# A change to a kernel

A Trainium2 kernel in raw Bass. Each change is traced through the code before it is run; then its result is given, and at the end why.

## The inputs

The reference program's inputs, by name, type and shape:

~~~text
x: float32 [16, 512, 512]
ctx_1024: float32 [16, 512, 512]
mask_Bx1xSxS2_fk1: float32 [16, 1, 512, 512]
L0_xattn_Wq: float32 [512, 1024]
L0_xattn_bq: float32 [1024]
L0_xattn_Wk: float32 [512, 1024]
L0_xattn_bk: float32 [1024]
L0_xattn_Wv: float32 [512, 1024]
L0_xattn_bv: float32 [1024]
L0_xattn_Wo: float32 [1024, 512]
L0_xattn_bo: float32 [512]
L0_xattn_gamma: float32 [512]
L0_xattn_beta: float32 [512]
~~~

## The kernel

This version passes the check below. Parts that the changes do not touch are left out, as marked.

~~~python
from contextlib import ExitStack
import concourse.bass as bass
from concourse import mybir
F32 = mybir.dt.float32
F32R = mybir.dt.float32r
ALU = mybir.AluOpType
ACT = mybir.ActivationFunctionType
P = 128
B, S, D = 16, 512, 512
H, DH = 16, 64
GROUPS = 2
GH = H // GROUPS
GW = GH * DH
PAIRS = GH // 2
QT, KT, DT = S // P, S // P, D // P
SCORE_SCALE = 1.0 / 8.0
LN_EPS = 1e-05
# ... lines 18 to 30 stand in the diff
    return [(name[0], int(name[1]), part) for part in parts]
SCHEDULE = [
    (some("O0", 0, 1, 2) + some("O1", 0, 1, 2) + some("O2", 0) + some("O0", 3) + some("O1", 3) + some("O2", 1),
# ... lines 34 to 43 left out
PARTS = {}
for _slot, (_parts, _counts) in enumerate(SCHEDULE):
    assert sum(_counts) == len(_parts)
    for _step, _count in enumerate(_counts):
        PARTS[_slot, _step], _parts = _parts[:_count], _parts[_count:]
LN_STEPS = {
    (1, 4): ("stats", 0), (1, 6): ("stats", 1), (2, 0): ("aggregate", 0), (2, 1): ("stats", 2), (2, 2): ("aggregate", 1),
# ... lines 51 to 64 stand in the diff
        def sb(name, shape, dt=F32):
            return ctx.enter_context(nc.sbuf_tensor(name, shape, dt))
        def ps(name, shape):
            return ctx.enter_context(nc.psum_tensor(name, shape, F32))
        def sem(name):
            return ctx.enter_context(nc.semaphore(name))
        partial = nc.dram_tensor("partial", (B, S, D), F32, kind="Internal").ap()
        w_hi = {w: sb(f"w{w}_hi", [P, DT, GW], F32R) for w in "qkv"}
        w_lo = {w: sb(f"w{w}_lo", [P, DT, GW], F32R) for w in "qkv"}
        w_hi["o"] = sb("wo_hi", [P, PAIRS, D], F32R)
        w_lo["o"] = sb("wo_lo", [P, PAIRS, D], F32R)
# ... lines 76 to 79 left out
        mask_sb = sb("mask_sb", [P, QT, S])
        acc = sb("acc", [P, QT, D])
        raw = sb("raw", [P, RAW_SLOTS, D])
        probs = sb("probs", [P, 2, QT, S])
        pT_hi = sb("pT_hi", [P, KT, S], F32R)
        pT_lo = sb("pT_lo", [P, KT, S], F32R)
        ctxT_hi = sb("ctxT_hi", [P, PAIRS, S], F32R)
        ctxT_lo = sb("ctxT_lo", [P, PAIRS, S], F32R)
        ctxT = sb("ctxT", [P, S])
        gamma_b, beta_b, bo_b = sb("gamma_b", [P, D]), sb("beta_b", [P, D]), sb("bo_b", [P, D])
        ident = sb("ident", [P, P])
# ... lines 91 to 96 stand in the diff
        score_ps = ps("score_ps", [P, SCORE_BANKS, S])
# ... lines 98 to 107 stand in the diff
        acc_in = [sem(f"acc_in{q}") for q in range(QT)]
        stored = [sem(f"stored{q}") for q in range(QT)]
# ... lines 110 to 119 stand in the diff
        max_negated = sem("max_negated")
        exp_done = sem("exp_done")
# ... lines 122 to 131 left out
        out_ready = sem("out_ready")
        acc_added = sem("acc_added")
# ... lines 134 to 138 left out
        centered = sem("centered")
        normed = sem("normed")
# ... lines 141 to 176 stand in the diff
            view = v_sb[:, tile, :].rearrange("p (j a e) -> p j a e", a=4, e=DH)
            return view[:, :, 1:3, :] if half else view[:, :, 0:4:3, :]
# ... lines 179 to 189 stand in the diff
                src, t = (x, j) if j < QT else (c, j - QT)
# ... lines 191 to 197 stand in the diff
            def load_mask(n, b, q):
                if not (isinstance(n, int) and n == 0):
                    sp.wait_ge(masked, (n * GH - 1) * QT + q + 1 + SCORE_BANKS)
                sp.dma_start(mask_sb[:, q, :], mask[b, 0, q * P:(q + 1) * P, :]).then_inc(mask_in[q], DMA)
            def load_acc(g, it, b, q):
                if not (isinstance(it, int) and it == 0):
                    sp.wait_ge(stored[q], it * DMA)
                src = (x, partial)[g]
                sp.dma_start(acc[:, q, :], src[b, q * P:(q + 1) * P, :]).then_inc(acc_in[q], DMA)
            def store(g, it, b, q):
                if g == 0:
                    sp.wait_ge(acc_added, out_no(it, q))
                else:
# ... lines 211 to 267 stand in the diff
        def _(pe):
            def three_products(bank, lhs, rhs, tile, is_first, is_last):
                nc.tensor.matmul(bank, lhs(0, tile), rhs(0, tile), start=is_first, stop=False)
                nc.tensor.matmul(bank, lhs(1, tile), rhs(0, tile), start=False, stop=False)
                return nc.tensor.matmul(bank, lhs(0, tile), rhs(1, tile), start=False, stop=is_last)
            def fill(n, kind, k, part, free):
# ... lines 274 to 279 stand in the diff
                    pe.wait_ge(raw_in[j % RAW_SLOTS], (n * (ROW_TILES // RAW_SLOTS) + j // RAW_SLOTS + 1) * DMA)
                    for t in range(DT):
                        mm = nc.tensor.transpose(bank[:, t * P:(t + 1) * P], raw[:, j % RAW_SLOTS, t * P:(t + 1) * P],
                                                 ident[:, :])
# ... lines 284 to 296 stand in the diff
                    if is_last:
                        mm.then_inc(v_ready, 1)
                else:
                    if k == 0:
                        pe.wait_ge(ctx_split, n * PAIRS + part + 1)
                    mm = three_products(bank, lambda a, t: (ctxT_hi, ctxT_lo)[a][:, t, k * P:(k + 1) * P],
                                        lambda r, t: (w_hi, w_lo)[r]["o"][:, t, :], part, is_first, is_last)
                    if is_last:
                        mm.then_inc(out_ready, 1)
# ... lines 306 to 312 stand in the diff
                qs = q_stack[:, par, ab, q * P:(q + 1) * P]
                nc.tensor.matmul(bank, qs, k_twice[:, par, ab, 0, :], start=True, stop=False)
                nc.tensor.matmul(bank, qs, k_twice[:, par, ab, 1, :], start=False, stop=True).then_inc(s_ready, 1)
            def transposes(it, h, t):
                if t == 0:
                    pe.wait_ge(p_ready, (it * GH + h + 1) * QT)
                pe.wait_ge(pT_split, (it * GH + h) * KT + t + 1)
                for q in range(QT):
                    mm = nc.tensor.transpose(pT_ps[:, t % PT_BANKS, q * P:(q + 1) * P],
                                             probs[:, h % 2, q, t * P:(t + 1) * P], ident[:, :])
# ... lines 323 to 329 stand in the diff
                v = v_sb[:, t, h * P:(h + 1) * P]
                nc.tensor.matmul(ctx_ps[:, :], v, pT_hi[:, t, :], start=(t == 0), stop=False)
                mm = nc.tensor.matmul(ctx_ps[:, :], v, pT_lo[:, t, :], start=False, stop=(t == KT - 1))
# ... lines 333 to 358 stand in the diff
                    for step in range(8):
                        if step < 4:
# ... lines 361 to 386 stand in the diff
                    nc.scalar.activation(columns_of(kind, 0, k), bank.rearrange("p (t s) -> p t s", t=DT),
                                         ACT.Copy).then_inc(tile_hi, 1)
                elif kind == "V":
                    act.wait_ge(v_ready, n * KT + k + 1)
# ... lines 391 to 406 stand in the diff
                    nc.scalar.activation(probs[:, h % 2, q, :], probs[:, h % 2, q, :], ACT.Exp,
                                         bias=neg_max[:, h % 2, q:q + 1],
                                         accum_out=row_sum[:, h % 2, q:q + 1]).then_inc(exp_done, 1)
            def transposed_hi(it, h, t):
                act.wait_ge(t_ready, (it * GH + h) * KT + t + 1)
                nc.scalar.activation(pT_hi[:, t, :], pT_ps[:, t % PT_BANKS, :], ACT.Copy).then_inc(pT_hi_done, 1)
            def cross(it, h):
                act.wait_ge(pv_ready, it * GH + h + 1)
                if h % 2 == 0 and not (isinstance(it, int) and it == 0 and h == 0):
# ... lines 416 to 436 stand in the diff
                            transposed_hi(it, slot, step)
# ... lines 438 to 456 stand in the diff
                if h == 0:
                    dve.wait_ge(mask_in[q], (n + 1) * DMA)
                wait_alone(dve, s_ready, (n * GH + h) * QT + q + 1)
                nc.vector.tensor_tensor_reduce(
                    out=probs[:, h % 2, q, :], in0=score_ps[:, q % SCORE_BANKS, :], in1=mask_sb[:, q, :],
                    scale=SCORE_SCALE, scalar=-3.0e38, op0=ALU.mult, op1=ALU.max,
                    accum_out=row_max[:, h % 2, q:q + 1]).then_inc(masked, 1)
            def invert_sums(n, h, half):
                dve.wait_ge(exp_done, (n * GH + h) * QT + 2 * half + 2)
                cols = slice(2 * half, 2 * half + 2)
                nc.vector.reciprocal(inv_sum[:, h % 2, cols], row_sum[:, h % 2, cols]).then_inc(sum_inverted, 1)
            def transposed_lo(it, h, t):
# ... lines 469 to 505 stand in the diff
                n = it - B
                if operation == "stats":
                    dve.wait_ge(acc_added, out_no(it, q))
                    nc.vector.bn_stats(stats[:, q, :], acc[:, q, :]).then_inc(stats_done, 1)
                elif operation == "aggregate":
                    wait_alone(dve, stats_done, n * QT + q + 1)
                    nc.vector.bn_aggr(moments[:, q, :], stats[:, q, :]).then_inc(moments_done, 1)
                elif operation == "center":
                    dve.wait_ge(moments_done, n * QT + q + 1)
                    nc.vector.scalar_tensor_tensor(
                        out=acc[:, q, :], in0=acc[:, q, :], scalar=moments[:, q, 0:1], in1=gamma_b[:, :],
                        op0=ALU.subtract, op1=ALU.mult).then_inc(centered, 1)
                else:
                    dve.wait_ge(rstd_done, n + 1)
                    dve.wait_ge(centered, n * QT + q + 1)
# ... lines 521 to 572 stand in the diff
            nc.gpsimd.memset(eps4[:, :], LN_EPS).then_inc(consts_set, 1)
            nc.gpsimd.memset(half4[:, :], -0.5).then_inc(consts_set, 1)
            pool.wait_ge(consts_set, 3)
            nc.gpsimd.affine_select(out=ident[:, :], in_=ident[:, :], compare_op=ALU.not_equal, fill=1.0, base=0,
                                    pattern=[[-1, P]], channel_multiplier=1).then_inc(consts_set, 1)
            def negate_max(n, h, half):
                wait_alone(pool, masked, (n * GH + h) * QT + 2 * half + 2 + SCORE_BANKS)
                cols = slice(2 * half, 2 * half + 2)
                nc.gpsimd.tensor_scalar(neg_max[:, h % 2, cols], row_max[:, h % 2, cols], -1.0, 1.0, ALU.mult,
                                        ALU.mult).then_inc(max_negated, 1)
            def normalize(n, h, half):
                wait_alone(pool, sum_inverted, (n * GH + h) * 2 + half + 1)
                for q in (2 * half, 2 * half + 1):
                    nc.gpsimd.tensor_scalar(probs[:, h % 2, q, :], probs[:, h % 2, q, :], inv_sum[:, h % 2, q:q + 1],
                                            1.0, ALU.mult, ALU.mult).then_inc(p_ready, 1)
            def split_context(it, p):
                i = it * PAIRS + p + 1
                if p == 0 and not (isinstance(it, int) and it == 0):
                    pool.wait_ge(out_ready, out_no(it - 1, QT - 1))
                wait_alone(pool, ctx_added, it * GH + 2 * p + 2 + CTX_BANKS)
                nc.gpsimd.tensor_scalar(ctxT_hi[:, p, :], ctxT[:, :], 1.0, 1.0, ALU.mult,
                                        ALU.mult).then_inc(ctx_hi_done, 1)
                pool.wait_ge(ctx_hi_done, i)
                nc.gpsimd.tensor_tensor(ctxT_lo[:, p, :], ctxT[:, :], ctxT_hi[:, p, :],
                                        ALU.subtract).then_inc(ctx_split, 1)
            def add_bo(it, q):
                pool.wait_ge(acc_in[q], (it + 1) * DMA)
                nc.gpsimd.tensor_tensor(acc[:, q, :], acc[:, q, :], bo_b[:, :], ALU.add).then_inc(bo_added, 1)
            def inverse_deviation(it):
                n = it - B
                pool.wait_ge(moments_done, (n + 1) * QT)
# ... lines 604 to 640 stand in the diff
    import numpy as _np
    import concourse.bacc as _bacc
# ... lines 643 to 650 left out
    args.append(nc.dram_tensor("out_0", (B, S, D), F32, kind="ExternalOutput").ap())
# ... lines 652 to 654 left out
~~~

## The check

Each version is built for the chip and then run in the instruction-level simulator with its race detector on. The run must end, and the outputs must be finite and agree with the reference within bounds. A version can fail by a data race, a semaphore race, a deadlock, NaN or inf, wrong values, a read of memory that it has not written, or a refusal by the build. The simulator fills memory that was never written with NaN and refuses most reads of bytes that still belong to an earlier tile.

## Change 1, to the kernel above

~~~diff
--- before.py
+++ after.py
@@ -18,13 +18,14 @@
 RAW_SLOTS = 4
 ROW_TILES = QT + KT
 SPLIT_TILES = ROW_TILES + KT
+LAST = GROUPS * B - 1
 DMA = 16
 SCORE_BANKS, PT_BANKS, CTX_BANKS = 2, 2, 1
 FILL_PARTS = {"Q": DT, "K": DT, "V": DT, "O": PAIRS, "X": 1, "C": 1}
 FILL_BANKS = 3
 FILL_BANK = dict(zip(
     "O0 O1 O2 Q2 K2 O3 Q3 X0 K3 X1 X2 X3 C0 C1 Q0 C2 C3 K0 V0 Q1 K1 V1 V2 V3".split(),
-    (2, 1, 0, 2, 1, 0, 2, 1, 0, 2, 1, 0, 2, 1, 0, 1, 2, 1, 0, 2, 1, 2, 1, 0)))
+    (1, 2, 0, 2, 1, 0, 2, 1, 0, 2, 1, 0, 2, 1, 0, 2, 1, 2, 0, 1, 2, 1, 2, 0)))
 def whole(*names):
     return [(name[0], int(name[1]), part) for name in names for part in range(FILL_PARTS[name[0]])]
 def some(name, *parts):
@@ -51,14 +52,22 @@
     (2, 5): ("center", 0), (2, 6): ("stats", 3), (2, 7): ("center", 1), (3, 0): ("aggregate", 2),
     (3, 1): ("aggregate", 3), (5, 5): ("center", 2), (5, 6): ("center", 3),
     (7, 0): ("scale", 0), (7, 1): ("scale", 1), (7, 2): ("scale", 2), (7, 3): ("scale", 3)}
-PROLOGUE_FILLS = [("X", t) for t in range(QT)] + [("C", t) for t in range(KT)] + \
-    [("Q", 0), ("K", 0), ("Q", 1), ("K", 1)] + [("V", t) for t in range(KT)]
+PROLOGUE_FILLS = [("X", t) for t in range(QT)] + [("Q", 0), ("Q", 1)] + [("C", t) for t in range(KT)] + \
+    [("K", 0), ("K", 1)] + [("V", t) for t in range(KT)]
 def is_ahead(kind, k):
     return kind in "XCV" or (kind in "KQ" and k < 2)
-def parts_of(slot, step, first, last):
-    return [p for p in PARTS[slot, step] if not (p[0] == "O" and first) and not (is_ahead(p[0], p[1]) and last)]
-def fills(slot, step, first, last):
-    return [(kind, k) for kind, k, part in parts_of(slot, step, first, last) if part == FILL_PARTS[kind] - 1]
+def parts_of(slot, step, start, end):
+    return [p for p in PARTS[slot, step] if not (p[0] == "O" and start) and not (is_ahead(p[0], p[1]) and end)]
+def fills(slot, step, start, end):
+    return [(kind, k) for kind, k, part in parts_of(slot, step, start, end) if part == FILL_PARTS[kind] - 1]
+WEIGHT_ORDER = ("qkvo", "vqko")
+WEIGHTS_AT = {(1, 7): ("v", 0), (2, 5): ("v", 1), (3, 0): ("q", 0), (3, 5): ("q", 1), (4, 0): ("k", 0), (4, 5): ("k", 1)}
+OUT_WEIGHTS_AT = {(4, 4): ("o", 0), (5, 4): ("o", 1)}
+def weights_at(g, slot, step, first, last):
+    table = WEIGHTS_AT if last and g < GROUPS - 1 else OUT_WEIGHTS_AT if first and g > 0 else {}
+    return [table[slot, step]] if (slot, step) in table else []
+def weight_no(g, w, half):
+    return 8 * g + 2 * WEIGHT_ORDER[g].index(w) + half + 1
 def cross_attention(nc, x, c, mask, wq, bq, wk, bk, wv, bv, wo, bo, gamma, beta, out):
     ctx = ExitStack()
     with ctx:
@@ -91,6 +100,7 @@
         bias_col = {n: sb(f"b{n}_col", [P, GROUPS * PAIRS]) for n in "qkv"}
         row_max, neg_max = sb("row_max", [P, 2, QT]), sb("neg_max", [P, 2, QT])
         row_sum, inv_sum = sb("row_sum", [P, 2, QT]), sb("inv_sum", [P, 2, QT])
+        w_stage = sb("w_stage", [P, DT // 2, GW])
         stats, moments = sb("stats", [P, QT, 6]), sb("moments", [P, QT, 2])
         eps4, half4 = sb("eps4", [P, QT]), sb("half4", [P, QT])
         var_eps, rstd = sb("var_eps", [P, QT]), sb("rstd", [P, QT])
@@ -98,10 +108,11 @@
         pT_ps = ps("pT_ps", [P, PT_BANKS, S])
         ctx_ps = ps("ctx_ps", [P, S])
         fill_ps = ps("fill_ps", [P, FILL_BANKS, S])
-        consts_in = sem("consts_in")
+        bias_in = sem("bias_in")
+        rows_in = sem("rows_in")
         consts_set = sem("consts_set")
-        w_in = {w: sem(f"w_in_{w}") for w in "qkvo"}
-        w_hi_done = sem("w_hi_done")
+        w_in = [sem(f"w_in{i}") for i in range(5)]
+        w_rounded = sem("w_rounded")
         w_split = sem("w_split")
         raw_in = [sem(f"raw_in{r}") for r in range(RAW_SLOTS)]
         mask_in = [sem(f"mask_in{q}") for q in range(QT)]
@@ -110,10 +121,10 @@
         x_ready = sem("x_ready")
         v_ready = sem("v_ready")
         tile_hi = sem("tile_hi")
-        tile_split = sem("tile_split")
-        qk_ready = sem("qk_ready")
-        qk_hi = sem("qk_hi")
-        qk_lo = sem("qk_lo")
+        tile_lo = sem("tile_lo")
+        qk_ready = {w: sem(f"{w}_ready") for w in "QK"}
+        qk_hi = {w: sem(f"{w}_hi") for w in "QK"}
+        qk_lo = {w: sem(f"{w}_lo") for w in "QK"}
         k_dup = [[sem(f"k_dup{i}{a}") for a in "ab"] for i in range(2)]
         s_ready = sem("s_ready")
         masked = sem("masked")
@@ -141,36 +152,44 @@
         waits_passed = sem("waits_passed")
         def tile_no(n, kind, k):
             return n * SPLIT_TILES + "XCV".index(kind) * KT + k + 1
-        def qk_no(n, kind, p):
-            return n * 2 * PAIRS + 2 * p + (kind == "K") + 1
+        def pair_no(n, p):
+            return n * PAIRS + p + 1
         def out_no(n, q):
             return n * QT + q + 1
         def fill_read(n, kind, k):
             if kind in "XCV":
-                return tile_split, tile_no(n, kind, k)
+                return tile_lo, tile_no(n, kind, k)
             if kind in "KQ":
-                return qk_lo, qk_no(n, kind, k)
+                return qk_lo[kind], pair_no(n, k)
             return acc_added, out_no(n, k)
         def batch_of(it, kind, k):
             if kind == "O":
                 return it - 1
             return it + 1 if is_ahead(kind, k) else it
-        def batches(eng, prologue, body, epilogue):
+        def weight_place(g, w, half):
+            no = weight_no(g, w, half)
+            if g == 0 and w in "qkv":
+                i = (no - 1) % 4
+                return probs[:, i // 2, 2 * (i % 2):2 * (i % 2) + 2, :], w_in[i], ((no - 1) // 4 + 1) * DMA
+            return w_stage[:, :, :], w_in[4], (no - weight_no(0, "v", 1)) * DMA
+        def group_of(g, kind, k, first, last):
+            if kind == "O":
+                return g - first
+            return g + (is_ahead(kind, k) and last)
+        def batches(eng, body):
             for g in range(GROUPS):
-                prologue(g)
                 body(g, 0, True, False)
                 with eng.Fori(1, B - 1) as b:
                     body(g, b, False, False)
                 body(g, B - 1, False, True)
-                epilogue(g)
         def wait_alone(eng, semaphore, value):
             eng.wait_ge(semaphore, value)
             if not isinstance(value, int):
                 eng.sem_inc(waits_passed, 1)
-        def head_at(it, h, last):
+        def head_at(it, h):
             if h < GH:
                 return it, h
-            return (None, None) if last else (it + 1, h - GH)
+            return (None, None) if isinstance(it, int) and it == LAST else (it + 1, h - GH)
         def columns_of(kind, half, tile):
             return xT[kind.lower()][half][:, :, tile * P:(tile + 1) * P]
         def v_part(tile, half):
@@ -179,11 +198,6 @@
         block = ctx.enter_context(nc.Block())
         @block.sync
         def _(sp):
-            for n, vec in (("q", bq), ("k", bk), ("v", bv)):
-                with nc.allow_non_contiguous_dma(reason="once, 1024 values to columns"):
-                    sp.dma_start(bias_col[n][:, :], vec.rearrange("(j p) -> p j", p=P)).then_inc(consts_in, DMA)
-            for dst, vec in ((gamma_b, gamma), (beta_b, beta), (bo_b, bo)):
-                sp.dma_start(dst[:, :], vec.partition_broadcast(P)).then_inc(consts_in, DMA)
             def load_raw(n, b, j):
                 if not (isinstance(n, int) and n * ROW_TILES + j < RAW_SLOTS):
                     sp.wait_ge(x_ready, n * ROW_TILES + j - RAW_SLOTS + 1)
@@ -191,7 +205,7 @@
                 sp.dma_start(raw[:, j % RAW_SLOTS, :], src[b, t * P:(t + 1) * P, :]).then_inc(
                     raw_in[j % RAW_SLOTS], DMA)
             def duplicate_keys(n, p):
-                sp.wait_ge(qk_lo, qk_no(n, "K", p))
+                sp.wait_ge(qk_lo["K"], pair_no(n, p))
                 for ab, (a, z) in ((0, (slice(0, DH), slice(DH, P))), (1, (slice(DH, P), slice(0, DH)))):
                     sp.dma_start(k_twice[z, p % 2, ab, :, :].bitcast(F32),
                                   k_twice[a, p % 2, ab, :, :].bitcast(F32)).then_inc(k_dup[p % 2][ab], DMA)
@@ -211,57 +225,81 @@
                     sp.wait_ge(normed, (it - B) * QT + q + 1)
                 dst = (partial, out)[g]
                 sp.dma_start(dst[b, q * P:(q + 1) * P, :], acc[:, q, :]).then_inc(stored[q], DMA)
-            def prologue(g):
-                if g:
-                    sp.wait_ge(out_ready, out_no(g * B - 1, QT - 1))
+            def load_weight(g, w, half):
+                no = weight_no(g, w, half)
+                if g == 0 and w == "v":
+                    sp.wait_ge(w_split, no - 4)
+                elif g > 0 or w == "o":
+                    sp.wait_ge(w_split, no - 1)
                 cols = slice(g * GW, (g + 1) * GW)
-                for i, (w, mat) in enumerate((("q", wq), ("k", wk), ("v", wv), ("o", wo))):
-                    if i >= 2:
-                        sp.wait_ge(w_split, 4 * g + i - 1)
-                    src = mat[cols, :].rearrange("(j p) n -> p j n", p=P) if w == "o" else \
-                        mat[:, cols].rearrange("(j p) n -> p j n", p=P)
-                    sp.dma_start(probs[:, i % 2, :, :], src).then_inc(w_in[w], DMA)
-                    if i < 2:
-                        for j in range(4 * i, 4 * i + 4):
-                            if i == 0:
-                                load_raw(g * B, 0, j)
-                for j in range(RAW_SLOTS, ROW_TILES):
-                    load_raw(g * B, 0, j)
+                src = wo[cols, :] if w == "o" else {"q": wq, "k": wk, "v": wv}[w][:, cols]
+                src = src.rearrange("(j p) n -> p j n", p=P)[:, 2 * half:2 * half + 2, :]
+                place, arrived, _ = weight_place(g, w, half)
+                sp.dma_start(place, src).then_inc(arrived, DMA)
+            def prologue():
+                for j in range(QT):
+                    load_raw(0, 0, j)
+                load_weight(0, "q", 0)
+                load_weight(0, "q", 1)
+                load_weight(0, "k", 0)
+                load_weight(0, "k", 1)
+                for j in range(QT, ROW_TILES):
+                    load_raw(0, 0, j)
+                load_weight(0, "v", 0)
+                load_weight(0, "v", 1)
                 for q in range(QT):
-                    load_mask(g * B, 0, q)
-                duplicate_keys(g * B, 0)
-                duplicate_keys(g * B, 1)
+                    load_mask(0, 0, q)
+                load_weight(0, "o", 0)
+                load_weight(0, "o", 1)
+                duplicate_keys(0, 0)
+                duplicate_keys(0, 1)
+                for dst, vec in ((bo_b, bo), (gamma_b, gamma), (beta_b, beta)):
+                    sp.dma_start(dst[:, :], vec.partition_broadcast(P)).then_inc(rows_in, DMA)
             def body(g, b, first, last):
                 it = b + g * B
+                start, end = g == 0 and first, g == GROUPS - 1 and last
+                next_b = 0 if last else b + 1
+                new_weights = last and not end
                 def renew_acc():
-                    if not first:
+                    if not start:
                         for q in range(QT):
-                            store(g, it - 1, b - 1, q)
+                            store(g - first, it - 1, B - 1 if first else b - 1, q)
                     for q in range(QT):
                         load_acc(g, it, b, q)
-                if not last:
+                if not end:
                     for j in range(RAW_SLOTS):
-                        load_raw(it + 1, b + 1, j)
+                        load_raw(it + 1, next_b, j)
                 duplicate_keys(it, 2)
                 if g == 0:
                     renew_acc()
-                if not last:
+                if new_weights:
+                    for half in range(2):
+                        load_weight(g + 1, "v", half)
+                    load_weight(g + 1, "q", 0)
+                if not end:
                     for j in range(RAW_SLOTS, RAW_SLOTS + 2):
-                        load_raw(it + 1, b + 1, j)
+                        load_raw(it + 1, next_b, j)
                 duplicate_keys(it, 3)
-                if not last:
+                if not end:
                     for j in range(RAW_SLOTS + 2, ROW_TILES):
-                        load_raw(it + 1, b + 1, j)
+                        load_raw(it + 1, next_b, j)
+                if new_weights:
+                    for w, half in (("q", 1), ("k", 0), ("k", 1)):
+                        load_weight(g + 1, w, half)
+                if first and g > 0:
+                    for half in range(2):
+                        load_weight(g, "o", half)
+                if not end:
                     duplicate_keys(it + 1, 0)
                     for q in range(QT):
-                        load_mask(it + 1, b + 1, q)
+                        load_mask(it + 1, next_b, q)
                     duplicate_keys(it + 1, 1)
                 if g == 1:
                     renew_acc()
-            def epilogue(g):
-                for q in range(QT):
-                    store(g, g * B + B - 1, B - 1, q)
-            batches(sp, prologue, body, epilogue)
+            prologue()
+            batches(sp, body)
+            for q in range(QT):
+                store(GROUPS - 1, LAST, B - 1, q)
             for q in range(QT):
                 sp.wait_ge(stored[q], GROUPS * B * DMA)
         @block.tensor
@@ -274,6 +312,8 @@
                 is_first, is_last = part == 0, part == FILL_PARTS[kind] - 1
                 if is_first and free is not None:
                     pe.wait_ge(*free)
+                if kind in "QKVO" and k == 0 and is_first and isinstance(n, int):
+                    pe.wait_ge(w_split, weight_no(n // B, kind.lower(), 1))
                 bank = fill_ps[:, FILL_BANK[f"{kind}{k}"], :]
                 if kind in "XC":
                     j = k if kind == "X" else QT + k
@@ -284,13 +324,13 @@
                     mm.then_inc(x_ready, 1)
                 elif kind in "KQ":
                     if k == 0 and is_first:
-                        pe.wait_ge(tile_split, tile_no(n, "X", QT - 1) if kind == "Q" else tile_no(n, "C", KT - 1))
+                        pe.wait_ge(tile_lo, tile_no(n, "X" if kind == "Q" else "C", KT - 1))
                     w = kind.lower()
                     act = xT["x" if kind == "Q" else "c"]
                     mm = three_products(bank, lambda a, t: (w_hi, w_lo)[a][w][:, t, k * P:(k + 1) * P],
                                         lambda r, t: act[r][:, t, :], part, is_first, is_last)
                     if is_last:
-                        mm.then_inc(qk_ready, 1)
+                        mm.then_inc(qk_ready[kind], 1)
                 elif kind == "V":
                     mm = three_products(bank, lambda a, t: xT["c"][a][:, t, k * P:(k + 1) * P],
                                         lambda r, t: (w_hi, w_lo)[r]["v"][:, t, :], part, is_first, is_last)
@@ -306,7 +346,7 @@
             def scores(n, h, q):
                 par, ab = (h // 2) % 2, h % 2
                 if q == 0:
-                    pe.wait_ge(qk_lo, qk_no(n, "K", h // 2))
+                    pe.wait_ge(qk_lo["Q"], pair_no(n, h // 2))
                     pe.wait_ge(k_dup[par][ab], (n * 2 + h // 4 + 1) * DMA)
                 pe.wait_ge(masked, (n * GH + h) * QT + q + 1)
                 bank = score_ps[:, q % SCORE_BANKS, :]
@@ -323,7 +363,7 @@
                 mm.then_inc(t_ready, 1)
             def values(it, h, t):
                 if h == 0 and t == 0:
-                    pe.wait_ge(tile_split, tile_no(it, "V", KT - 1))
+                    pe.wait_ge(tile_lo, tile_no(it, "V", KT - 1))
                 if t == 0:
                     pe.wait_ge(ctx_added, it * GH + h + 1)
                 pe.wait_ge(pT_split, (it * GH + h) * KT + t + 1 + PT_BANKS)
@@ -333,26 +373,19 @@
                 if t == KT - 1:
                     mm.then_inc(pv_ready, 1)
             users = {}
-            def prologue(g):
-                n = g * B
-                if g == 0:
-                    pe.wait_ge(consts_set, 4)
-                users.clear()
+            def prologue():
+                pe.wait_ge(consts_set, 4)
                 for kind, k in PROLOGUE_FILLS:
                     bank = FILL_BANK[f"{kind}{k}"]
-                    free = users.get(bank)
-                    if free is None and g:
-                        free = (acc_added, out_no(n - 1, QT - 1))
-                    if (kind, k) == ("Q", 0):
-                        pe.wait_ge(w_split, 4 * g + 4)
                     for part in range(FILL_PARTS[kind]):
-                        fill(n, kind, k, part, free)
-                    users[bank] = fill_read(n, kind, k)
+                        fill(0, kind, k, part, users.get(bank))
+                    users[bank] = fill_read(0, kind, k)
                 for h in range(2):
                     for q in range(QT):
-                        scores(n, h, q)
+                        scores(0, h, q)
             def body(g, b, first, last):
                 it = b + g * B
+                start, end = g == 0 and first, g == GROUPS - 1 and last
                 users.clear()
                 users.update((FILL_BANK[f"V{t}"], fill_read(it, "V", t)) for t in range(KT))
                 for slot in range(GH):
@@ -361,26 +394,31 @@
                             transposes(it, slot, step)
                         else:
                             values(it, slot, step - 4)
-                            n, h = head_at(it, slot + 2, last)
+                            n, h = head_at(it, slot + 2)
                             if n is not None:
                                 scores(n, h, step - 4)
-                        for kind, k, part in parts_of(slot, step, first, last):
+                        for kind, k, part in parts_of(slot, step, start, end):
                             n = batch_of(it, kind, k)
                             bank = FILL_BANK[f"{kind}{k}"]
                             fill(n, kind, k, part, users[bank])
                             if part == FILL_PARTS[kind] - 1:
                                 users[bank] = fill_read(n, kind, k)
-            def epilogue(g):
-                it = g * B + B - 1
-                for q in range(QT):
-                    bank = FILL_BANK[f"O{q}"]
-                    for part in range(FILL_PARTS["O"]):
-                        fill(it, "O", q, part, users[bank])
-                    users[bank] = fill_read(it, "O", q)
-            batches(pe, prologue, body, epilogue)
+            prologue()
+            batches(pe, body)
+            for q in range(QT):
+                bank = FILL_BANK[f"O{q}"]
+                for part in range(FILL_PARTS["O"]):
+                    fill(LAST, "O", q, part, users[bank])
+                users[bank] = fill_read(LAST, "O", q)
         @block.scalar
         def _(act):
-            def evacuate(n, kind, k):
+            def round_weight(g, w, half):
+                place, arrived, value = weight_place(g, w, half)
+                act.wait_ge(arrived, value)
+                if g > 0 and w == "o" and half == 0:
+                    act.wait_ge(out_ready, out_no(g * B - 1, QT - 1))
+                nc.scalar.activation(w_hi[w][:, 2 * half:2 * half + 2, :], place, ACT.Copy).then_inc(w_rounded, 1)
+            def evacuate(g, n, kind, k):
                 bank = fill_ps[:, FILL_BANK[f"{kind}{k}"], :]
                 if kind in "XC":
                     act.wait_ge(x_ready, n * ROW_TILES + (k if kind == "X" else QT + k) + 1)
@@ -391,16 +429,13 @@
                     nc.scalar.activation(v_part(k, 0), bank.rearrange("p (j a e) -> p j a e", a=2, e=DH),
                                          ACT.Copy).then_inc(tile_hi, 1)
                 elif kind in "KQ":
-                    act.wait_ge(qk_ready, qk_no(n, kind, k))
+                    act.wait_ge(qk_ready[kind], pair_no(n, k))
+                    col = g * PAIRS + k
                     for ab, part in ((0, slice(0, DH)), (1, slice(DH, P))):
                         dst = k_twice[part, k % 2, ab, 0, :] if kind == "K" else q_stack[part, k % 2, ab, :]
                         last = nc.scalar.activation(dst, bank[part, :], ACT.Identity,
-                                                    bias=bias_of(kind, n, k)[part, :])
-                    last.then_inc(qk_hi, 1)
-            group = [0]
-            def bias_of(kind, n, k):
-                col = group[0] * PAIRS + k
-                return bias_col[kind.lower()][:, col:col + 1]
+                                                    bias=bias_col[kind.lower()][part, col:col + 1])
+                    last.then_inc(qk_hi[kind], 1)
             def exponentials(n, h, half):
                 act.wait_ge(max_negated, (n * GH + h) * 2 + half + 1)
                 for q in (2 * half, 2 * half + 1):
@@ -416,21 +451,25 @@
                     act.wait_ge(ctx_split, it * PAIRS + h // 2)
                 dst, src = (slice(0, DH), slice(DH, P)) if h % 2 == 0 else (slice(DH, P), slice(0, DH))
                 nc.scalar.activation(ctxT[dst, :], ctx_ps[src, :], ACT.Copy).then_inc(ctx_crossed, 1)
-            def prologue(g):
-                group[0] = g
-                if g == 0:
-                    act.wait_ge(consts_in, 6 * DMA)
-                n = g * B
-                for i, w in enumerate("qkvo"):
-                    act.wait_ge(w_in[w], (g + 1) * DMA)
-                    nc.scalar.activation(w_hi[w][:, :, :], probs[:, i % 2, :, :], ACT.Copy).then_inc(w_hi_done, 1)
+            def prologue():
+                for n, vec in (("q", bq), ("k", bk), ("v", bv)):
+                    with nc.allow_non_contiguous_dma(reason="once, 1024 values to columns"):
+                        act.dma_start(bias_col[n][:, :], vec.rearrange("(j p) -> p j", p=P)).then_inc(bias_in, DMA)
                 for kind, k in PROLOGUE_FILLS:
-                    evacuate(n, kind, k)
-                exponentials(n, 0, 0)
-                exponentials(n, 0, 1)
-                exponentials(n, 1, 0)
+                    if k == 0 and kind in "QKV":
+                        for half in range(2):
+                            round_weight(0, kind.lower(), half)
+                    if (kind, k) == ("Q", 0):
+                        act.wait_ge(bias_in, 3 * DMA)
+                    evacuate(0, 0, kind, k)
+                exponentials(0, 0, 0)
+                exponentials(0, 0, 1)
+                exponentials(0, 1, 0)
+                for half in range(2):
+                    round_weight(0, "o", half)
             def body(g, b, first, last):
                 it = b + g * B
+                start, end = g == 0 and first, g == GROUPS - 1 and last
                 for slot in range(GH):
                     for step in range(8):
                         if step < 4:
@@ -438,19 +477,26 @@
                         if step == 0 and slot > 0:
                             cross(it, slot - 1)
                         for at, ahead, half in ((1, 1, 1), (7, 2, 0)):
-                            n, h = head_at(it, slot + ahead, last)
+                            n, h = head_at(it, slot + ahead)
                             if step == at and n is not None:
                                 exponentials(n, h, half)
-                        for kind, k in fills(slot, step, first, last):
-                            evacuate(batch_of(it, kind, k), kind, k)
+                        for kind, k in fills(slot, step, start, end):
+                            evacuate(group_of(g, kind, k, first, last), batch_of(it, kind, k), kind, k)
+                        for w, half in weights_at(g, slot, step, first, last):
+                            round_weight(g + last, w, half)
                 cross(it, GH - 1)
-            batches(act, prologue, body, lambda g: None)
+            prologue()
+            batches(act, body)
         @block.vector
         def _(dve):
             nc.vector.sem_inc(masked, SCORE_BANKS)
             nc.vector.sem_inc(pT_split, PT_BANKS)
             nc.vector.sem_inc(ctx_added, CTX_BANKS)
-            group = [0]
+            def split_weight(g, w, half):
+                dve.wait_ge(w_rounded, weight_no(g, w, half))
+                part = slice(2 * half, 2 * half + 2)
+                nc.vector.tensor_tensor(w_lo[w][:, part, :], weight_place(g, w, half)[0], w_hi[w][:, part, :],
+                                        ALU.subtract).then_inc(w_split, 1)
             def is_late(step, kind):
                 return step == 0 or (4 <= step < 7 and kind in "QKO")
             def mask_and_max(n, h, q):
@@ -469,37 +515,37 @@
                 dve.wait_ge(pT_hi_done, (it * GH + h) * KT + t + 1)
                 nc.vector.tensor_tensor(pT_lo[:, t, :], pT_ps[:, t % PT_BANKS, :], pT_hi[:, t, :],
                                         ALU.subtract).then_inc(pT_split, 1)
-            def add_context(it, h):
+            def add_context(g, it, h):
                 dve.wait_ge(ctx_crossed, it * GH + h + 1)
                 part = slice(0, DH) if h % 2 == 0 else slice(DH, P)
-                col = group[0] * PAIRS + h // 2
+                col = g * PAIRS + h // 2
                 nc.vector.scalar_tensor_tensor(
                     out=ctxT[part, :], in0=ctx_ps[part, :], scalar=bias_col["v"][part, col:col + 1],
                     in1=ctxT[part, :], op0=ALU.add, op1=ALU.add).then_inc(ctx_added, 1)
-            def evacuate(n, kind, k):
+            def evacuate(g, n, kind, k):
                 bank = fill_ps[:, FILL_BANK[f"{kind}{k}"], :]
                 if kind in "KQ":
-                    dve.wait_ge(qk_hi, qk_no(n, kind, k))
-                    col = group[0] * PAIRS + k
+                    dve.wait_ge(qk_hi[kind], pair_no(n, k))
+                    col = g * PAIRS + k
                     for ab, part, other in ((0, slice(0, DH), slice(DH, P)), (1, slice(DH, P), slice(0, DH))):
                         hi = k_twice[part, k % 2, ab, 0, :] if kind == "K" else q_stack[part, k % 2, ab, :]
                         lo = k_twice[part, k % 2, ab, 1, :] if kind == "K" else q_stack[other, k % 2, ab, :]
                         last = nc.vector.scalar_tensor_tensor(
                             out=lo, in0=bank[part, :], scalar=bias_col[kind.lower()][part, col:col + 1], in1=hi,
                             op0=ALU.add, op1=ALU.subtract)
-                    last.then_inc(qk_lo, 1)
+                    last.then_inc(qk_lo[kind], 1)
                 elif kind in "XC":
                     dve.wait_ge(tile_hi, tile_no(n, kind, k))
                     nc.vector.tensor_tensor(columns_of(kind, 1, k), bank.rearrange("p (t s) -> p t s", t=DT),
-                                            columns_of(kind, 0, k), ALU.subtract).then_inc(tile_split, 1)
+                                            columns_of(kind, 0, k), ALU.subtract).then_inc(tile_lo, 1)
                 elif kind == "V":
                     dve.wait_ge(tile_hi, tile_no(n, kind, k))
                     nc.vector.tensor_tensor(v_part(k, 1), bank.rearrange("p (j a e) -> p j a e", a=2, e=DH),
-                                            v_part(k, 0), ALU.subtract).then_inc(tile_split, 1)
+                                            v_part(k, 0), ALU.subtract).then_inc(tile_lo, 1)
                 elif kind == "O":
                     dve.wait_ge(out_ready, out_no(n, k))
                     dve.wait_ge(acc_in[k], (n + 1) * DMA)
-                    if group[0] == 0:
+                    if g == 0:
                         dve.wait_ge(bo_added, n * QT + k + 1)
                     nc.vector.tensor_tensor(acc[:, k, :], bank, acc[:, k, :], ALU.add).then_inc(acc_added, 1)
             def layer_norm(it, operation, q):
@@ -521,52 +567,53 @@
                     nc.vector.scalar_tensor_tensor(
                         out=acc[:, q, :], in0=acc[:, q, :], scalar=rstd[:, q:q + 1], in1=beta_b[:, :],
                         op0=ALU.mult, op1=ALU.add).then_inc(normed, 1)
-            def prologue(g):
-                group[0] = g
-                if g == 0:
-                    dve.wait_ge(consts_in, 6 * DMA)
-                n = g * B
-                for i, w in enumerate("qkvo"):
-                    dve.wait_ge(w_hi_done, 4 * g + i + 1)
-                    nc.vector.tensor_tensor(w_lo[w][:, :, :], probs[:, i % 2, :, :], w_hi[w][:, :, :],
-                                            ALU.subtract).then_inc(w_split, 1)
+            def prologue():
                 for kind, k in PROLOGUE_FILLS:
-                    evacuate(n, kind, k)
+                    if k == 0 and kind in "QKV":
+                        for half in range(2):
+                            split_weight(0, kind.lower(), half)
+                    if (kind, k) == ("Q", 0):
+                        dve.wait_ge(bias_in, 3 * DMA)
+                    evacuate(0, 0, kind, k)
                 for h in range(2):
                     for q in range(QT):
-                        mask_and_max(n, h, q)
+                        mask_and_max(0, h, q)
                     if h == 0:
-                        invert_sums(n, 0, 0)
-                        invert_sums(n, 0, 1)
+                        invert_sums(0, 0, 0)
+                        invert_sums(0, 0, 1)
+                for half in range(2):
+                    split_weight(0, "o", half)
+                dve.wait_ge(rows_in, 3 * DMA)
             def body(g, b, first, last):
                 it = b + g * B
+                start, end = g == 0 and first, g == GROUPS - 1 and last
                 for slot in range(GH):
                     for step in range(8):
-                        ended = [f for at in (step - 1, step) if at >= 0 for f in fills(slot, at, first, last)
+                        ended = [f for at in (step - 1, step) if at >= 0 for f in fills(slot, at, start, end)
                                  if (at < step) == is_late(at, f[0])]
                         if step < 4:
                             transposed_lo(it, slot, step)
-                        elif head_at(it, slot + 2, last)[0] is not None:
-                            mask_and_max(*head_at(it, slot + 2, last), step - 4)
+                        elif head_at(it, slot + 2)[0] is not None:
+                            mask_and_max(*head_at(it, slot + 2), step - 4)
                         if step == 1 and slot > 0:
-                            add_context(it, slot - 1)
-                        n, h = head_at(it, slot + 1, last)
+                            add_context(g, it, slot - 1)
+                        n, h = head_at(it, slot + 1)
                         if n is not None and step in (1, 3):
                             invert_sums(n, h, (step - 1) // 2)
                         for kind, k in ended:
-                            evacuate(batch_of(it, kind, k), kind, k)
+                            evacuate(group_of(g, kind, k, first, last), batch_of(it, kind, k), kind, k)
+                        for w, half in weights_at(g, slot, step, first, last):
+                            split_weight(g + last, w, half)
                         if g == 1 and not first and (slot, step) in LN_STEPS:
                             layer_norm(it - 1, *LN_STEPS[slot, step])
-                add_context(it, GH - 1)
-            def epilogue(g):
-                it = g * B + B - 1
+                add_context(g, it, GH - 1)
+            prologue()
+            batches(dve, body)
+            for q in range(QT):
+                evacuate(GROUPS - 1, LAST, "O", q)
+            for operation in ("stats", "aggregate", "center", "scale"):
                 for q in range(QT):
-                    evacuate(it, "O", q)
-                if g == 1:
-                    for operation in ("stats", "aggregate", "center", "scale"):
-                        for q in range(QT):
-                            layer_norm(it, operation, q)
-            batches(dve, prologue, body, epilogue)
+                    layer_norm(LAST, operation, q)
         @block.gpsimd
         def _(pool):
             nc.gpsimd.memset(ident[:, :], 0.0).then_inc(consts_set, 1)
@@ -604,37 +651,35 @@
                 nc.gpsimd.tensor_tensor(var_eps[:, :], moments[:, :, 1], eps4[:, :], ALU.add).then_inc(eps_added, 1)
                 pool.wait_ge(eps_added, n + 1)
                 nc.gpsimd.tensor_tensor(rstd[:, :], var_eps[:, :], half4[:, :], ALU.pow).then_inc(rstd_done, 1)
-            def prologue(g):
-                if g == 0:
-                    pool.wait_ge(consts_in, 6 * DMA)
-                n = g * B
+            def prologue():
                 for half in range(2):
-                    negate_max(n, 0, half)
+                    negate_max(0, 0, half)
                 for half in range(2):
-                    normalize(n, 0, half)
-                negate_max(n, 1, 0)
+                    normalize(0, 0, half)
+                negate_max(0, 1, 0)
+                pool.wait_ge(rows_in, 3 * DMA)
             def body(g, b, first, last):
                 it = b + g * B
+                start, end = g == 0 and first, g == GROUPS - 1 and last
                 for slot in range(GH):
                     for step in range(8):
                         for at, ahead, work, half in ((0, 1, negate_max, 1), (2, 1, normalize, 0),
                                                       (4, 1, normalize, 1), (6, 2, negate_max, 0)):
-                            n, h = head_at(it, slot + ahead, last)
+                            n, h = head_at(it, slot + ahead)
                             if step == at and n is not None:
                                 work(n, h, half)
-                        if slot == 0 and step == 0 and not first:
+                        if slot == 0 and step == 0 and not start:
                             split_context(it - 1, PAIRS - 1)
                         if slot in (2, 4, 6) and step == 2:
                             split_context(it, slot // 2 - 1)
-                        if g == 0 and slot in (5, 6) and step in (0, 4):
-                            add_bo(it, (slot - 5) * 2 + step // 4)
+                        if g == 0 and slot >= 4 and step == 0:
+                            add_bo(it, slot - 4)
                         if g == 1 and not first and slot == 4 and step == 0:
                             inverse_deviation(it - 1)
-            def epilogue(g):
-                split_context(g * B + B - 1, PAIRS - 1)
-                if g == 1:
-                    inverse_deviation(g * B + B - 1)
-            batches(pool, prologue, body, epilogue)
+            prologue()
+            batches(pool, body)
+            split_context(LAST, PAIRS - 1)
+            inverse_deviation(LAST)
 _INS = ['x', 'ctx_1024', 'mask_Bx1xSxS2_fk1', 'L0_xattn_Wq', 'L0_xattn_bq', 'L0_xattn_Wk', 'L0_xattn_bk',
         'L0_xattn_Wv', 'L0_xattn_bv', 'L0_xattn_Wo', 'L0_xattn_bo', 'L0_xattn_gamma', 'L0_xattn_beta']
 def kernel(**inputs):
~~~

### Trace

1. Diff in order.
- Constants: `LAST`; `FILL_BANK` is a new map over 3 PSUM banks.
- `PROLOGUE_FILLS` puts Q0, Q1 before the C tiles; `parts_of`/`fills` take `start`/`end`; `WEIGHT_ORDER`, `WEIGHTS_AT`, `OUT_WEIGHTS_AT`, `weight_no` are new.
- Buffers: `w_stage` of [128, 2, 512] fp32.
- Semaphores: `consts_in` becomes `bias_in` and `rows_in`; `w_in` becomes five; `w_rounded` replaces `w_hi_done`; `tile_lo` replaces `tile_split`; `qk_*` become one per Q and K.
- Helpers: `pair_no`, `weight_place`, `group_of`; `batches` loses its per-group prologue and epilogue.
- sync: weights in halves, bias loads moved to scalar, row vectors loaded last, weights of group 1 loaded inside bodies.
- tensor: `w_split` waits before Q, K, V, O. scalar: `round_weight`. vector: `split_weight`. gpsimd: `rows_in`, `add_bo` moved to slots 4 to 7.

2. Space. The printed SBUF tensors take 64 KiB of weights, 8 each for mask, acc and raw, 16 each for probs, the pT pair and the ctxT pair, 2 for ctxT, 6 for the row vectors and 0.5 for ident: 147,968 bytes. Small vectors add about 416 and `w_stage` adds 4,096, giving 152,480. Lines 76 to 79 are left out. From their uses, xT is 32 KiB, v_sb 16, k_twice 16 and q_stack 8, so 73,728 more: 226,208. The Trainium skill's SBUF page gives 224 KiB active, 229,376 bytes, of which about 208 KiB is left after descriptor scratch. The inferred total already stood above 208 KiB before the change, so no refusal can be established here.

3. Weight numbers. For g=0, `weight_no` gives q 1,2; k 3,4; v 5,6; o 7,8. For g=1: v 9,10; q 11,12; k 13,14; o 15,16. `weight_place` puts q0,q1 in probs[0], k0,k1 in probs[1], v0,v1 back in probs[0] with a second increment on `w_in[0]`, `w_in[1]` (value 32). The o halves and all of g=1 go to `w_stage` on `w_in[4]`: o0 at (7-6)*16=16, o1 at 32, v0 of g=1 at 48. Counts agree with the number of loads.

4. Does v0 overwrite q0 too early? `sp.wait_ge(w_split, no - 4)` is w_split>=1 for no=5. The vector engine raises 1 after subtracting q0, and before that it waited on `w_rounded`, so the scalar read has ended too. Ordered. The same wait separates the two increments on `w_in[0]`.

5. Prologue on tensor, by hand. Banks: X0 1, X1 2, X2 1, X3 0, Q0 0, Q1 1, C0 2, C1 1, C2 2, C3 1, K0 2, K1 2, V0 0, V1 1, V2 2, V3 0. Every reuse takes `users.get(bank)`, for example Q0 waits on tile_lo of X3. Q0 also waits w_split>=2, K0 w_split>=4, V0 w_split>=6. Scalar and vector both treat q before Q0, k before K0, v before V0, matching the order of loads. sync issues raw 4 to 7 after x_ready 1 to 4, which need only X0 to X3 transposes. All this can progress, and w_split arrives at 6 once v1 is split.

6. What does sync do next? In order:
`load_mask(0, 0, q)`, which at n=0 has no wait;
`load_weight(0, "o", 0)`;
`load_weight(0, "o", 1)`;
`duplicate_keys(0, 0)`;
`duplicate_keys(0, 1)`.
For o, the branch `elif g > 0 or w == "o": sp.wait_ge(w_split, no - 1)` is taken. o0 has no=7 and waits for 6: met by v1. o1 has no=8 and waits for 7: that is the split of o0.

7. Where is o0 split? On vector, `prologue` runs all fills, then `mask_and_max(0, h, q)` for h=0,1 and q=0..3 with `invert_sums`, and only afterwards `for half in range(2): split_weight(0, "o", half)`. On scalar, `round_weight(0, "o", half)` likewise follows `exponentials(0, 0, 0)`, `(0, 0, 1)`, `(0, 1, 0)`. So the seventh increment of w_split lies behind the first mask step.

8. Can the first mask step run without sync? It has `wait_alone(dve, s_ready, (n * GH + h) * QT + q + 1)`, so s_ready>=1. That increment comes from `scores(0, 0, 0)` on tensor, which first does `pe.wait_ge(k_dup[par][ab], (n * 2 + h // 4 + 1) * DMA)`: k_dup[0][0]>=16. The only printed increment of k_dup is in `duplicate_keys`, and its first call, `duplicate_keys(0, 0)`, is queued on sync behind the wait of step 6.

9. Closing the ring: sync waits w_split>=7; vector must pass s_ready>=1 before it can give that; tensor must pass k_dup[0][0]>=16 before s_ready; sync must pass w_split>=7 before k_dup. Is there a preset that breaks it? The printed presets are `sem_inc(masked, SCORE_BANKS)`, `sem_inc(pT_split, PT_BANKS)` and `sem_inc(ctx_added, CTX_BANKS)`; none concerns w_split or k_dup. `split_weight` is the sole printed place that increments w_split. Could o1 use another buffer, so that the wait is not reached? `weight_place` returns the one `w_stage`, and the wait is unconditional for o. Each queue issues its waits in program order, so no schedule escapes.

10. The bias move. Scalar issues three loads to `bias_in` and both scalar and vector wait 48 before Q0, covering the v column too. Full-count waits satisfy the DMA page's rule on the increment of 16. Nothing faulty. `rows_in` is awaited by gpsimd and vector at the end of their prologues, and sync issues those loads after the stalled wait, so they hang along with it.

11. Group change, briefly. In the last body of group 0, sync issues v0 of g=1 after `renew_acc`, whose stores wait `acc_added` of O3, while vector waits for v0 at (1,7). Whether O3 is evacuated before that rests on schedule lines left out, as does whether Q3 and K3 precede (3,0) and (4,0). These places are never reached in the run.

12. Weighing. No race, NaN or wrong number is seen in the prologue before the stall: staging reuse, banks and counts up to w_split=6 are ordered. The cycle of step 9 is certain on every schedule, since it comes from fixed program order on sync, vector and tensor at the first batch. Legality of the new operands shows no objection: rounding is a copy from SBUF to SBUF, and splitting has two SBUF inputs, both starting at partition 0. The forecast is a deadlock in the prologue, with sync held at the load of the second half of wo.

Verdict before the run: it deadlocks (chance of passing: 3 in 100).

### Result

The version deadlocked.

~~~text
DeadlockException: Deadlock detected!
simulate(): machine quiescent with 26 timeline(s) still parked — deadlock:
  core 0 I-5042: parked on SemWait { wait: SyncWait { sync_type: semaphore, id: 142, ant_name: Some("max_negated"), wait_mode: sem_ge_imm, wait_value: Some(1), wait_reg: None }, receive_overhead_ns: 8 }
  core 0 I-6553: parked on SemWait { wait: SyncWait { sync_type: semaphore, id: 140, ant_name: Some("s_ready"), wait_mode: sem_ge_imm, wait_value: Some(1), wait_reg: None }, receive_overhead_ns: 7 }
  core 0 I-768: parked on SemWait { wait: SyncWait { sync_type: semaphore, id: 136, ant_name: Some("k_dup0a"), wait_mode: sem_ge_imm, wait_value: Some(16), wait_reg: None }, receive_overhead_ns: 12 }
  core 0 I-79: parked on SemWait { wait: SyncWait { sync_type: semaphore, id: 109, ant_name: Some("w_split"), wait_mode: sem_ge_imm, wait_value: Some(7), wait_reg: None }, receive_overhead_ns: 0 }
[cut]
~~~

## Trying a fix

Step 9 found it: `w_split` 7 holds sync, `k_dup0a` 16 tensor, `s_ready` 1 vector, `max_negated` 1 scalar; the message is cut there. Key copies must precede wo's loads. Step 11's v loads likely hide the same slip behind `renew_acc`; they and q's second half move earlier.

~~~diff
--- before.py
+++ after.py
@@ -250,8 +250,8 @@
                 for q in range(QT):
                     load_mask(0, 0, q)
+                duplicate_keys(0, 0)
+                duplicate_keys(0, 1)
                 load_weight(0, "o", 0)
                 load_weight(0, "o", 1)
-                duplicate_keys(0, 0)
-                duplicate_keys(0, 1)
                 for dst, vec in ((bo_b, bo), (gamma_b, gamma), (beta_b, beta)):
                     sp.dma_start(dst[:, :], vec.partition_broadcast(P)).then_inc(rows_in, DMA)
@@ -270,4 +270,7 @@
                     for j in range(RAW_SLOTS):
                         load_raw(it + 1, next_b, j)
+                if new_weights:
+                    for half in range(2):
+                        load_weight(g + 1, "v", half)
                 duplicate_keys(it, 2)
                 if g == 0:
@@ -275,6 +278,5 @@
                 if new_weights:
                     for half in range(2):
-                        load_weight(g + 1, "v", half)
-                    load_weight(g + 1, "q", 0)
+                        load_weight(g + 1, "q", half)
                 if not end:
                     for j in range(RAW_SLOTS, RAW_SLOTS + 2):
@@ -285,6 +287,6 @@
                         load_raw(it + 1, next_b, j)
                 if new_weights:
-                    for w, half in (("q", 1), ("k", 0), ("k", 1)):
-                        load_weight(g + 1, w, half)
+                    for half in range(2):
+                        load_weight(g + 1, "k", half)
                 if first and g > 0:
                     for half in range(2):
~~~

The key copies need only `qk_lo` of K0 and K1, which precede the V fills, so the first scores can run and wo's halves follow. In the last body of group 0 the v halves wait only for counts 8 and 9, and q's second half for 11, before anything likely needs the delayed loads. Load order and counts stay. The remaining risk is the left-out schedule: K0 or the k halves could still meet a wait too early, or a race hidden by the stall could show. Chance of passing: 77 in 100.

The patched version passed the check.

The pass confirms that the prologue's ring is gone: a cure, on no chip run. "Key copies must precede wo's loads" is too wide: `load_weight(0, "o", 0)` waits for 6, which the v halves supply, so moving the second half alone would do. The other three hunks rest on a guess at left-out lines and were not tested alone. In the last body of group 0, raw tiles 4 to 7 and `duplicate_keys(it, 3)` now queue behind the wait for 11, and `duplicate_keys(it, 2)` and `renew_acc` behind the wait for 9.

## Why change 1 failed

The rule is in the code: each engine takes its waits in program order, so an increment queued behind a wait cannot satisfy that wait. In the kernel before the change sync also waited on `w_split` before `duplicate_keys`, but vector split all four weights ahead of its fills and masks, so the value came without the keys. The ring consists of the kernel's own waits, so a chip would hang as well (not run).

The trace in hindsight. The forecast of a deadlock was right, and steps 6 to 9 decided it. The bank list of step 5, the weight numbers of step 3 and the 226,208 bytes of step 2 recount correctly. The last 73,728 bytes there rest on left-out lines; the run got past the build, which settles that doubt against a refusal. Step 11 left the group change open on schedule lines not printed. The patched version runs through it with the v loads and q's second half moved earlier; whether the places first chosen for those loads would have stalled stays open.

To carry over. When a load that waits for a staging buffer to be emptied, or the work that empties the buffer, moves within an engine's queue, find where the emptying increment is issued, and check that nothing before that point depends on work queued behind the load.
